# A change to a kernel

A Trainium2 kernel in raw Bass. Each change is traced through the code before it is run; then its result is given, and at the end why.

## The inputs

From the reference program:

~~~python
kernel_name = 'mk_xattn_ffn_d4_seqx_r4_4443a2'
~~~

The reference program's inputs, by name, type and shape:

~~~text
x: float32 [4, 512, 512]
ctx_512: float32 [4, 512, 128]
L0_xattn_W_k: float32 [128, 128]
L0_xattn_b_k: float32 [128]
L0_xattn_ln_gamma: float32 [512]
L0_xattn_ln_beta: float32 [512]
L0_ffn_w_gate_up: float32 [4096, 512]
L0_ffn_w_proj: float32 [512, 2048]
L1_xattn_Wq: float32 [512, 512]
L1_xattn_Wkv_expand: float32 [1024, 128]
L1_xattn_Wout: float32 [512, 512]
L1_ffn_Wg: float32 [512, 4]
L1_ffn_bg: float32 [4]
L1_ffn_W1: float32 [4, 512, 2048]
L1_ffn_W2: float32 [4, 2048, 512]
L2_ffn_router_weight: float32 [8, 512]
L2_ffn_gate_up_proj: float32 [8, 704, 512]
L2_ffn_down_proj: float32 [8, 512, 352]
L2_ffn_sh_gate_w: float32 [1408, 512]
L2_ffn_sh_up_w: float32 [1408, 512]
L2_ffn_sh_down_w: float32 [512, 1408]
L2_ffn_shared_gate_w: float32 [1, 512]
L3_ffn_wg: float32 [512, 8]
L3_ffn_w1: float32 [8, 256, 512]
L3_ffn_w2: float32 [8, 512, 256]
~~~

## The kernel

This version passes the check below. Parts that the changes do not touch are left out, as marked.

~~~python
from contextlib import ExitStack, contextmanager
import numpy as np
import concourse.bass as bass
from concourse import mybir
ALU = mybir.AluOpType
ACT = mybir.ActivationFunctionType
AX = mybir.AxisListType
F32 = mybir.dt.float32
F32R = mybir.dt.float32r
BF16 = mybir.dt.bfloat16
I32 = mybir.dt.int32
P = 128
B, S, D = 4, 512, 512
DC = D // P
TB = S // P
NT = B * TB
N = B * S
DMA = 16
EXPERTS1, CAP1 = 4, N // 4
EXPERTS2, TOP2 = 8, 2
BLOCK2 = 256
BLOCKS2 = (N * TOP2 + EXPERTS2 * (BLOCK2 - 1)) // BLOCK2
# ... lines 23 to 33 left out
        self.ident = self.sb(ctx, "ident", [P, P])
# ... lines 35 to 40 left out
    def sb(self, ctx, name, shape, dt=F32):
        return ctx.enter_context(self.nc.sbuf_tensor(name, shape, dt))
    def ps(self, ctx, name, shape, dt=F32):
# ... lines 44 to 46 left out
        self.used.update(sem.num for sem in made)
# ... lines 48 to 50 left out
        self.memory, self.block, self.psum = memory, block, psum
        self.banks = [psum[:, 512 * n:512 * (n + 1)] for n in range(8)]
    def tiles(self, n):
        return self.banks[n].rearrange("p (c q) -> p c q", q=P)
# ... lines 55 to 61 left out
        psum = k.ps(memory, f"psum{k.rooms}", [P, 8 * 512])
# ... lines 63 to 102 left out
        self.scale, self.result, self.quant = pair("scale", BF16), pair("result", BF16), pair("quant", BF16)
# ... lines 104 to 107 left out
        self.grouped, self.split, self.summed, self.scaled, self.step, self.worked, self.done, self.left, self.repeated = k.sems(
            ctx, "qz", "grouped split summed scaled step worked done left repeated")
# ... lines 110 to 133 left out
        mag, scale, step = self.mag[s][:, :], self.scale[s][:, :], self.step
# ... lines 135 to 166 left out
def stage_norm(k, nm, xT=None, tokens=None, rows=None, joined=None, beside=None, before=None, bank=0):
    with stage_room(k, joined) as room:
        ctx, block = room.memory, room.block
# ... lines 170 to 250 left out
        def _(act):
# ... lines 252 to 256 left out
            def apply(b, s):
                for u in range(TB):
# ... lines 259 to 264 left out
                    else:
                        dst = normed[u][:, :]
# ... lines 267 to 302 left out
def stage_ffn(k, nm, xT, stream, func, gated, units, unit_rows, unroll, weights_by_block=False, exact=False,
              scale=None, rms=False, store=None, beside=None, joined=None, xT_made=None,
# ... lines 305 to 313 left out
    with stage_room(k, joined) as room:
        ctx, block = room.memory, room.block
# ... lines 316 to 323 left out
        if rms:
            square = k.sb(ctx, f"{nm}_square", [P, S])
            sumsq = k.sb(ctx, f"{nm}_sumsq", [P, S])
            inv = k.sb(ctx, f"{nm}_inv", [P, TB])
# ... lines 328 to 358 left out
        def split_hi(act, landed, product, raw, hi, made, q, slot, landings, first=False):
# ... lines 360 to 363 left out
        def split_lo(dve, landed, product, raw, hi, lo, hi_made, made, q, slot, landings, first=False):
# ... lines 365 to 509 left out
        def _(dve):
            def take(b, unit, done):
                dve.wait_ge(out_product, CR + done)
                for t in range(TB):
# ... lines 514 to 518 left out
                    factor = inv[:, t:t + 1] if rms else scale(b * TB + t, unit)
# ... lines 520 to 527 left out
            def body(b, it, opening):
                for r in range(unroll):
# ... lines 530 to 541 left out
                    if rms:
                        first = opening and r == 0
                        dst = sumsq if first else square
# ... lines 545 to 576 left out
def stage_xattn0(k, xT, w_in, w_out, room, xT_made, probs):
    EPS = 1e-6 * S
    ctx, block = room.memory, room.block
# ... lines 580 to 587 left out
    minus_max, total, inv = (k.sb(ctx, f"x0_{n}", [P, TB]) for n in ("minus_max", "total", "inv"))
# ... lines 589 to 733 left out
def stage_attend(k, nm, q_g, k_g, v_g, groups, heads, hd, causal, factor, onto_x=False, beside=None, queries=None):
    H = heads
    SHARED_KV = H == 4
    W = P // 2 if SHARED_KV else P
# ... lines 738 to 740 left out
    USED = 3 * hd
    OW = P // H
    PAIRS = H * TB
    HALF = PAIRS // 2
    RING = 2 * H
    SLOTS = 4
    Q_OPS, K_OPS = 4, 6 if SHARED_KV else 3
    MASKED = -1e30
    if SHARED_KV:
        LAST, VALUES, MAX, RES, Q, K = 1, (5, 9, 13), (8, 11), 7, (3, 15), (12,)
    else:
        LAST, VALUES, MAX, RES, Q, K = 0, (2, 4, 6), (3, 4), 2, (1, 6), (5, 7)
    with stage_room(k) as room:
        ctx, block = room.memory, room.block
        def sb(name, shape, dt=F32):
            return k.sb(ctx, f"{nm}_{name}", shape, dt)
        arr = [sb(f"arr{r}", [P, TB, H, W], F32R) for r in range(SLOTS)]
        arr_k = sb("arr_k", [P, TB, 2, W], F32R)
        qT = [sb(f"qT{r}", [P, 2, S], F32R) for r in range(2)]
        qT_max = [sb(f"qT_max{r}", [P, 2, S], F32R) for r in range(2)]
        kT = [sb(f"kT{r}", [P, 2, S], F32R) for r in range(SLOTS)]
        vals = [sb(f"vals{r}", [P, TB, VH, OW]) for r in range(2)]
        probs = [sb(f"probs{n}", [P, S]) for n in range(RING)]
        resT = sb("resT", [P, S])
        maxima, inv = sb("maxima", [P, TB, H]), sb("inv", [P, TB, H])
# ... lines 766 to 769 left out
        score, scoreT, res, turn = room.banks[0:2], room.banks[2:4], room.banks[4], [room.tiles(n) for n in (5, 6)]
# ... lines 771 to 783 left out
        def is_first(s):
            return isinstance(s, int) and s == 0
# ... lines 786 to 797 left out
        def stack_group(pool, g, ring, first=False):
# ... lines 799 to 884 left out
        def _(pe):
# ... lines 886 to 897 left out
            def turn_max(ring, n):
                turn_into((n + 1) % 2, lambda t: stack(arr[ring], t, n)).then_inc(turned_max, 1)
# ... lines 900 to 919 left out
            def scores_T(g, ring, n):
                t, h = n // H, n % H
                lo = t * P if causal else 0
# ... lines 923 to 931 left out
            def results(g, ring, t, first=False):
# ... lines 933 to 936 left out
                lo = t * P if causal else 0
                for h in range(H):
                    n = t * H + h
                    pe.wait_ge(exped, 2 + PAIRS * g + n + 1)
                    pe.matmul(res[h * OW:(h + 1) * OW, lo:S], vals[ring % 2][:, t, h % VH, :], probs[n % RING][:, 0:S - lo],
                              start=(t == 0), stop=(t == TB - 1), tile_position=(0, h * OW), skip_group_check=True).then_inc(valued, 1)
# ... lines 943 to 962 left out
            pe.wait_ge(consts, CONSTS)
# ... lines 964 to 976 left out
            pe.wait_ge(maxed, 2 + 2 * PAIRS)
            def slot(s, ring, ahead, piece):
# ... lines 979 to 981 left out
                for n in range(PAIRS):
# ... lines 983 to 994 left out
                    if n == RES and not first:
                        pe.wait_ge(res_moved, s)
# ... lines 997 to 1006 left out
                    if n == MAX[1] and ahead >= 1:
                        if not first:
                            pe.wait_ge(finished, s)
# ... lines 1010 to 1022 left out
            pe.wait_ge(res_moved, groups)
            pe.wait_ge(finished, groups - 1)
# ... lines 1025 to 1028 left out
        def _(act):
            act.sem_inc(exped, 2)
            if SHARED_KV:
                act.wait_ge(keys_cleared, SLOTS)
            def move_q(g, ring, n):
                act.wait_ge(turned_q, 2 * g + n + 1)
                act.activation(qT[ring % 2][:, n, :], flat((n + 1) % 2), ACT.Copy).then_inc(moved_q, 1)
            def move_k(g, ring):
                act.wait_ge(turned_k0, g + 1)
                act.activation(kT[ring][0:W, 0, :], flat(1)[0:W, :], ACT.Copy).then_inc(moved_ka, 1)
            def move_max(g, ring, n):
                act.wait_ge(turned_max, 2 * g + n + 1)
                act.activation(qT_max[ring % 2][:, n, :], flat((n + 1) % 2), ACT.Copy).then_inc(moved_max, 1)
            def move_res(g):
                act.wait_ge(valued, RING + PAIRS * (g + 1))
                act.wait_ge(turned_res, g + 1)
                act.activation(resT[:, :], res[:, :], ACT.Copy).then_inc(res_moved, 1)
            for g in range(3):
                if g == 2:
                    for n in range(2):
                        move_max(0, 0, n)
                    act.wait_ge(scored, PAIRS)
# ... lines 1051 to 1053 left out
            def slot(s, ring, ahead, piece):
                one, three = (ring + 1) % SLOTS, (ring + 3) % SLOTS
                for n in range(PAIRS):
                    lo = n // H * P if causal else 0
                    act.wait_ge(scoredT, PAIRS * s + n + 1)
                    act.wait_ge(valued, PAIRS * s + n + 1)
                    act.activation(probs[n % RING][:, 0:S - lo], scoreT[n % 2][:, 0:S - lo], ACT.Exp, scale=factor).then_inc(exped, 1)
# ... lines 1061 to 1073 left out
        def _(dve):
            dve.sem_inc(maxed, 2)
            dve.sem_inc(added, 1)
            if SHARED_KV:
                dve.wait_ge(keys_cleared, SLOTS)
            dve.wait_ge(consts, CONSTS)
            def max_tile(g, n, first=False):
                h, t = n // TB, n % TB
                width = P * (t + 1) if causal else S
                dve.wait_ge(scored, PAIRS * g + n + 1)
                dve.tensor_reduce(maxima[:, t, h:h + 1], (score + scoreT)[n % (4 if first else 2)][:, 0:width], AX.X, ALU.max).then_inc(maxed, 1)
            def put_maxima(g, ring):
                hi, lo = arr[ring][:, :, :, USED], arr[ring][:, :, :, USED + 1]
                dve.wait_ge(maxed, 2 + PAIRS * (g + 1))
                dve.tensor_copy(hi, maxima[:, :, :]).then_inc(max_put, 1)
                dve.wait_ge(max_put, 2 * g + 1)
                dve.tensor_tensor(lo, maxima[:, :, :], hi.bitcast(F32), ALU.subtract).then_inc(max_put, 1)
                dve.wait_ge(max_put, 2 * g + 2)
            def move_k(g, ring):
                dve.wait_ge(turned_k0 if SHARED_KV else turned_k1, g + 1)
                rows = slice(W, P) if SHARED_KV else slice(0, P)
                dve.tensor_copy(kT[ring][rows, 1, :], flat(1)[rows, :]).then_inc(moved_kb, 1)
            def keep_values(g, ring):
                dst = vals[ring % 2][:, :, :, 0:hd].rearrange("p t h d -> p (t h) d")
                dve.tensor_copy(dst, per_head(v_g, g)).then_inc(vals_kept, 1)
            def finish(g):
                dve.wait_ge(turned_res, g + 2)
                r = turn[0][:, :, :].rearrange("p t (h o) -> p t h o", h=H)
                dve.reciprocal(inv[:, :, :], r[:, :, :, hd]).then_inc(inv_made, 1)
# ... lines 1103 to 1105 left out
                dst = result[:, :, :].rearrange("p t (h d) -> p t h d", h=H) if onto_x else q_g[:, bass.ds(g, 1), :, :].rearrange("p o t (h d) -> p (o t) h d", h=H)
                dve.tensor_tensor(dst, r[:, :, :, 0:hd], inv[:, :, :].rearrange("p t (h o) -> p t h o", o=1).to_broadcast([P, TB, H, hd]),
                                  ALU.mult).then_inc(finished, 1)
            keep_values(0, 0)
            move_k(0, 0)
            for n in range(PAIRS):
# ... lines 1112 to 1114 left out
            for n in range(PAIRS):
                max_tile(1, n, True)
            move_k(2, 2)
            def slot(s, ring, ahead, piece):
                one, two, three = ((ring + d) % SLOTS for d in (1, 2, 3))
                if ahead >= 1:
                    put_maxima(s + 1, one)
                for n in range(PAIRS):
                    if ahead >= 2:
                        max_tile(s + 2, n)
                    if n == RES + 1:
                        if not is_first(s):
                            finish(s - 1)
                            dve.wait_ge(valued, RING + PAIRS * s)
                        if ahead >= 1:
                            keep_values(s + 1, one)
                    if n == min(K[-1] + 1, PAIRS - 1) and ahead >= 3:
# ... lines 1132 to 1138 stand in the diff
    PAIRS = H * TB
    SETS = PAIRS // 2
    RING, SLOTS = 2 * H, 4
    OW = P // H
# ... lines 1143 to 1149 stand in the diff
            return k.sb(ctx, f"{nm}_{name}", shape, dt)
        xT = [sb(f"xT_{part}", [P, DC, N], F32R) for part in ("hi", "lo")]
        qT = [sb(f"qT{r}", [P, 2, S], F32R) for r in range(SLOTS)]
        kT = [sb(f"kT{r}", [P, S], F32R) for r in range(SLOTS)]
# ... lines 1154 to 1168 stand in the diff
            with engine.Fori(0, ROUNDS) as j:
                for r in range(ROUND):
                    slot(ROUND * j + r + 1, r + 1, j, SLOTS)
            for s in range(ROUND * ROUNDS + 1, GROUPS):
                slot(s, s - ROUND * ROUNDS, ROUNDS, GROUPS - 1 - s)
        def is_first(s):
            return isinstance(s, int) and s == 0
        def use(place, j):
            return (ROUND // SLOTS) * j + place // SLOTS
        def batch_piece(place, j):
            return j + place // ROUND, place % ROUND
        def head_tile(n):
# ... lines 1181 to 1194 stand in the diff
        def spill(sp, b):
            sp.wait_ge(made, before + TB * (b + 1))
            part = slice(b * S, (b + 1) * S)
            for dst, src in zip((q_hi, q_lo), xT):
                sp.dma_start(dst.rearrange("(c p) t -> p c t", p=P)[:, :, part], src[:, :, part].bitcast(F32)).then_inc(spilled, DMA)
        @block.sync
        def _(sp):
            sp.wait_ge(cleared, SLOTS)
            def load(place, j):
                b, n = batch_piece(place, j)
                r, tokens = place % SLOTS, bass.ds(b * S, S)
                for par in range(2):
                    for i, src in enumerate((q_hi, q_lo, q_hi)):
                        at = HALF * par + HD * i
                        rows = src[n * H * HD:(n + 1) * H * HD, tokens].rearrange("(jj par d) t -> par d jj t", jj=2, par=2)
                        sp.dma_start(qT[r][at:at + HD, :, :].bitcast(F32), rows[par]).then_inc(landed[r], DMA)
# ... lines 1211 to 1239 stand in the diff
            pe.sem_inc(valued, RING)
            pe.sem_inc(turned_res, 1)
            def scores(g, place, j, n):
                jj, par, t = head_tile(n)
                r, m = place % SLOTS, n // 2
                if n == 0:
                    pe.wait_ge(landed[r], LOADS * DMA * (use(place, j) + 1))
                if n % 2 == 0:
                    pe.wait_ge(maxed, SETS * g + m + 1)
                mm = pe.matmul(score[m % 2][:, 512 * (n % 2):512 * (n % 2) + S], qT[r][half(par, USED), jj, t * P:(t + 1) * P],
                               kT[r][half(par, USED), :], start=True, stop=True)
                if n % 2 == 1:
                    mm.then_inc(scored, 1)
            def scores_T(g, place, j, n):
# ... lines 1254 to 1261 stand in the diff
                    pe.wait_ge(vals_kept, g + 1)
                    if not is_first(g):
                        pe.wait_ge(res_moved, g)
                for h in range(H):
                    n = t * H + h
# ... lines 1267 to 1288 stand in the diff
                    scores_T(s, place, j, n)
                    if ahead >= 2:
                        scores(s + 2, place + 2, j, n)
                    if n == LAST and not first:
# ... lines 1293 to 1337 stand in the diff
        def _(dve):
# ... lines 1339 to 1358 stand in the diff
                dve.reciprocal(inv[:, :, :], r[:, :, :, HD]).then_inc(inv_made, 1)
                dve.wait_ge(inv_made, g + 1)
                dve.wait_ge(added, g + 1)
                dve.tensor_tensor(result[:, :, :].rearrange("p t (h d) -> p t h d", h=H), r[:, :, :, 0:HD],
                                  inv[:, :, :].rearrange("p t (h o) -> p t h o", o=1).to_broadcast([P, TB, H, HD]), ALU.mult).then_inc(finished, 1)
            for m in range(SETS):
                max_set(0, m)
            split_maxima(0, 0)
            for m in range(SETS):
                max_set(1, m)
            def slot(s, place, j, ahead):
                if ahead >= 1:
                    split_maxima(s + 1, place + 1)
                for m in range(SETS):
                    if ahead >= 2:
                        max_set(s + 2, m)
                    if m == (RES + 1) // 2 and not is_first(s):
                        finish(s - 1)
            all_slots(dve, slot)
            finish(GROUPS - 1)
        @block.gpsimd
        def _(pool):
            def keep_values(g, place):
                if not (isinstance(g, int) and g < 2):
                    pool.wait_ge(valued, RING + PAIRS * (g - 1))
                src = ctx_g[:, bass.ds(g, 1), :, :].rearrange("p o t d -> p (o t) d")
                pool.tensor_copy(vals[place % 2][:, :, 0:HD], src).then_inc(vals_kept, 1)
            def add(g, place, j):
                b, n = batch_piece(place, j)
# ... lines 1388 to 1394 stand in the diff
                    keep_values(s + 1, place + 1)
                if not is_first(s):
                    add(s - 1, place - 1, j)
            all_slots(pool, slot)
            add(GROUPS - 1, GROUPS - 1 - ROUND * ROUNDS, ROUNDS)
def stage_project(k, nm, q_g, weights, onto_x, joined=None, rows_made=None, between=None):
    PIECES = q_g.shape[1] // B
    with stage_room(k, joined) as room:
        ctx, block = room.memory, room.block
        raw, w_hi, w_lo = k.sb(ctx, f"{nm}_raw", [P, DC, D]), k.sb(ctx, f"{nm}_w_hi", [P, DC, D], F32R), k.sb(ctx, f"{nm}_w_lo", [P, DC, D], F32R)
        fed = [k.sb(ctx, f"{nm}_fed{s}", [P, D]) for s in range(2)]
        hi = [k.sb(ctx, f"{nm}_hi{s}", [P, DC, P], F32R) for s in range(2)]
        lo = [k.sb(ctx, f"{nm}_lo{s}", [P, DC, P], F32R) for s in range(2)]
        gap = k.sb(ctx, f"{nm}_gap", [P, TB])
        turned_ps, out = [room.tiles(s) for s in range(2)], room.banks[2:4]
# ... lines 1410 to 1417 left out
        def _(act):
            act.wait_ge(landed, DMA)
            act.activation(w_hi[:, :, :], raw[:, :, :], ACT.Copy).then_inc(w_hi_made, 1)
# ... lines 1421 to 1437 left out
        def _(pe):
            pe.sem_inc(turned, 2)
            def turn(b, t):
# ... lines 1441 to 1469 left out
        def _(act):
            act.sem_inc(product, 2)
            with act.Fori(0, B) as b:
                for t in range(TB):
                    act.wait_ge(turned, 2 + TB * b + t + 1)
                    act.wait_ge(product, TB * b + t + 1)
                    act.activation(hi[t % 2][:, :, :], turned_ps[t % 2][:, :, :], ACT.Copy).then_inc(hi_made, 1)
# ... lines 1477 to 1502 left out
def stage_keys_values(k, nm, ctxT, weights, k_g, v_g, k_hi, k_lo, joined=None):
    PIECES = k_g.shape[1] // B
    with stage_room(k, joined) as room:
        ctx, block = room.memory, room.block
        w_raw, w_hi, w_lo = k.sb(ctx, f"{nm}_raw", [P, 2 * D]), k.sb(ctx, f"{nm}_w_hi", [P, 2 * D], F32R), k.sb(ctx, f"{nm}_w_lo", [P, 2 * D], F32R)
        c_raw = k.sb(ctx, f"{nm}_c", [P, N + S])
        c_hi, c_lo = ([k.sb(ctx, f"{nm}_c_{n}{s}", [P, S], F32R) for s in range(2)] for n in ("hi", "lo"))
# ... lines 1510 to 1520 left out
        def _(sp):
            sp.dma_start(w_raw[:, :], weights).then_inc(w_landed, DMA)
            sp.dma_start(c_raw[:, 0:N], ctxT).then_inc(c_landed, DMA)
            sp.dma_start(c_raw[:, N:N + S], ctxT[:, 0:S]).then_inc(c_landed, DMA)
            for s in range(2):
                sp.sem_inc(kept[s], 2 * DMA)
            def batch(b, s):
                sp.wait_ge(c_lo_made, b + 1)
                for dst, src in ((k_hi, c_hi), (k_lo, c_lo)):
                    sp.dma_start(dst[:, bass.ds(b * S, S)], src[s][:, :].bitcast(F32)).then_inc(kept[s], DMA)
# ... lines 1531 to 1547 left out
        def _(act):
            act.sem_inc(k_taken, 2)
            act.wait_ge(w_landed, DMA)
            act.activation(w_hi[:, :], w_raw[:, :], ACT.Copy).then_inc(w_hi_made, 1)
            act.wait_ge(c_landed, 2 * DMA)
            act.sem_inc(product, 2 * TB)
            def split(b, s, uses):
                act.wait_ge(kept[s], 2 * DMA * (uses + 1))
                act.wait_ge(product, TB * b + TB)
                act.activation(c_hi[s][:, :], c_raw[:, bass.ds(b * S, S)], ACT.Copy).then_inc(c_hi_made, 1)
            def batch(b, s, j):
                split(b + 1, 1 - s, j + s)
                for t in range(TB):
                    act.wait_ge(product, 2 * TB + TB * b + t + 1)
                    act.activation(place(k_g, b, t), out[0][t % 2][:, :].rearrange("p (n f) -> p n f", n=PIECES), ACT.Copy).then_inc(k_taken, 1)
# ... lines 1563 to 1567 left out
        def _(dve):
# ... lines 1569 to 1571 left out
            def split(b, s):
# ... lines 1573 to 1581 left out
def stage_route(k, nm, xT, weights, experts, top, probs, choice=None, bias=None, gates=0, straight=False, joined=None,
                xT_made=None, early=None):
    E, R = experts, experts + (1 if gates else 0)
    with stage_room(k, joined) as room:
        ctx, block = room.memory, room.block
# ... lines 1587 to 1592 left out
        top1, total, inv = (k.sb(ctx, f"{nm}_{n}", [P, NT]) for n in ("top1", "total", "inv"))
        columns_ps, turned_ps = room.banks[0][0:R, :], room.tiles(1)
        zeroed, landed, w_hi_made, w_lo_made, product, columns_made, turned, taken, compared, step, exped = k.sems(
# ... lines 1596 to 1698 left out
def emit_picks(dve, step, n, choice, top, keeps, slot, probs, number, tiles, last, slots, homes, factors):
    picked, part, has, at, none = tiles
# ... lines 1701 to 1723 left out
def stage_capacity(k, nm, probs, choice, top, slots, homes, factors):
    nc = k.nc
    E, CAP = EXPERTS1, CAP1
    LAST = E * CAP
    WAYS, ROUNDS = 7, 10
    with ExitStack() as ctx:
        score = k.sb(ctx, f"{nm}_score", [P, E, NT])
# ... lines 1731 to 1735 left out
        best, room = k.sb(ctx, f"{nm}_best", [P, E]), k.sb(ctx, f"{nm}_room", [P, E])
        above, tied, kept, before, place, fits, ones = (k.sb(ctx, f"{nm}_{n}", [P, E, NT]) for n in (
            "above", "tied", "kept", "before", "place", "fits", "ones"))
# ... lines 1739 to 1741 left out
        number, has, at, none = (k.sb(ctx, f"{nm}_{n}", [P, NT]) for n in ("number", "has", "at", "none"))
# ... lines 1743 to 1838 left out
def stage_spread(k, nm, probs, choice, top, slots, homes, factors, table, joined=None):
    E, C = EXPERTS2, len(HID2)
    LAST = BLOCKS2 * BLOCK2
    SHIFT = BLOCK2.bit_length() - 1
    with stage_room(k, joined) as room:
        ctx, block = room.memory, room.block
        chosen, before, place, ones, slot_e = (k.sb(ctx, f"{nm}_{n}", [P, E, NT]) for n in ("chosen", "before", "place", "ones", "slot_e"))
# ... lines 1846 to 1848 left out
        number, has, at, none = (k.sb(ctx, f"{nm}_{n}", [P, NT]) for n in ("number", "has", "at", "none"))
        block_f, row_f = k.sb(ctx, f"{nm}_block_f", [P, BLOCKS2]), k.sb(ctx, f"{nm}_row_f", [P, C])
        needs, through, start = (k.sb(ctx, f"{nm}_{n}", [P, E]) for n in ("needs", "through", "start"))
# ... lines 1852 to 1918 left out
def emit_dispatch(pool, rows, slots, top, gathered, last, sent, after=()):
# ... lines 1920 to 1926 left out
def stage_turn(k, nm, rows, xT, joined, rows_made):
    U = 4
    with stage_room(k, joined) as room:
        ctx, block = room.memory, room.block
# ... lines 1931 to 1934 left out
        tiles = rows.rearrange("(t p) d -> t p d", p=P)
# ... lines 1936 to 2001 left out
def stage_experts(k, nm, stream, table, gathered, y, func, fetched, scratch):
    nc = k.nc
    C, BT = len(HID2), BLOCK2 // P
    W1 = 2 * D
    with ExitStack() as ctx:
# ... lines 2007 to 2014 left out
        rows, out = (cut(BT * D).rearrange("p (t d) -> p t d", t=BT) for _ in range(2))
# ... lines 2016 to 2036 left out
        def _(sp):
            sp.sem_inc(turned, 1)
            sp.dma_start(rows[:, :, :], rows_of(gathered, 0)).then_inc(rows_landed, DMA)
            with sp.Fori(0, BLOCKS2) as b:
                sp.wait_ge(turned, b + 2)
                sp.dma_start(rows[:, :, :], rows_of(gathered, b + 1)).then_inc(rows_landed, DMA)
            sp.wait_ge(rows_landed, (BLOCKS2 + 1) * DMA)
        @block.tensor
        def _(pe):
            pe.sem_inc(hid_product, C)
            pe.sem_inc(out_product, C)
            def turn(b):
# ... lines 2049 to 2094 left out
        def _(act):
            act.sem_inc(out_made, BT)
            def split(b, c):
# ... lines 2098 to 2100 left out
                act.activation(w_hi[c][:, 0:W1], raw[c][:, 0:W1], ACT.Copy).then_inc(w1_hi_made, 1)
                act.wait_ge(out_product, g + 1)
                act.activation(w_hi[c][:, W1:W1 + D], raw[c][:, W1:W1 + D], ACT.Copy).then_inc(w2_hi_made, 1)
            def tokens(b):
                act.wait_ge(turned, b + 2)
                act.wait_ge(hid_product, C * b + C)
                for t in range(BT):
                    act.activation(x_hi[:, :, t * P:(t + 1) * P], turned_ps[t][:, :, :], ACT.Copy).then_inc(x_hi_made, 1)
            def take(b, first):
# ... lines 2110 to 2112 left out
                for t in range(BT):
                    act.activation(out[:, t, :], out_ps[t][:, :], ACT.Copy).then_inc(out_made, 1)
                act.wait_ge(out_made, BT * b + 2 * BT)
                act.dma_start(rows_of(y, b), out[:, :, :]).then_inc(stored, DMA)
            def body(b, last, position):
                if position > 0:
                    take(b - 1, position == 1)
                for c in range(C):
# ... lines 2121 to 2123 left out
                    act.activation(gate[c][0:n, :], hid_ps[c][0:n, 0:BLOCK2], func).then_inc(activated, 1)
# ... lines 2125 to 2128 left out
                    act.activation(hid_hi[c][0:n, :], hid[c][0:n, :], ACT.Copy).then_inc(hid_hi_made, 1)
# ... lines 2130 to 2142 left out
            act.wait_ge(stored, BLOCKS2 * DMA)
        @block.vector
        def _(dve):
            dve.sem_inc(hid_made, C)
            dve.sem_inc(x_lo_made, BT)
            def split(b, c):
# ... lines 2149 to 2159 left out
            def body(b, last):
                for c in range(C):
                    g, n = b * C + c, HID2[c]
                    dve.wait_ge(activated, g + 1)
                    dve.tensor_tensor(hid[c][0:n, :], gate[c][0:n, :], hid_ps[c][0:n, BLOCK2:2 * BLOCK2], ALU.mult).then_inc(hid_made, 1)
# ... lines 2165 to 2174 left out
            split(0, 1)
            tokens(0)
            body(0, False)
            with dve.Fori(1, BLOCKS2 - 1) as b:
                body(b, False)
            body(BLOCKS2 - 1, True)
def stage_store(k, out):
    with ExitStack() as ctx:
# ... lines 2183 to 2185 left out
        def _(sp):
            out_rows = out.rearrange("b (t p) d -> p (b t) d", p=P)
            for b in range(B):
                tiles = slice(b * TB, (b + 1) * TB)
                sp.dma_start(out_rows[:, tiles, :], k.x[:, tiles, :]).then_inc(stored, DMA)
            sp.wait_ge(stored, B * DMA)
GROUPS = B * 8
HEAD1, HEAD2 = 32, 16
EXPERTS3 = 8
SHARED = 4
def of_batch(t_g, b, t):
    return t_g[:, :, t, :].rearrange("p (n b) f -> p n b f", b=B)[:, :, bass.ds(b, 1), :].rearrange("p n o f -> p (n o) f")
# ... lines 2198 to 2204 stand in the diff
            return [k.sb(ctx, f"{nm}_{part}", [P, DC, N], F32R) for part in ("xT_hi", "xT_lo")]
        early = program.enter_context(ExitStack())
        zeros = k.sb(early, "zeros", [P, D])
        slots_cleared = program.enter_context(nc.semaphore("slots_cleared"))
        def clear_slots(sp):
            for name in ("gathered1", "gathered2"):
                rows = scratch[name].rearrange("(t p) d -> p t d", p=P)
                sp.dma_start(rows, zeros[:, :].rearrange("p (o d) -> p o d", o=1).to_broadcast([P, rows.shape[1], D])).then_inc(slots_cleared, DMA)
            sp.dma_start(scratch["answers1"][N:N + 1, :], zeros[0:1, :]).then_inc(slots_cleared, DMA)
            sp.wait_ge(slots_cleared, 3 * DMA)
        stage_load(k, zeros)
        with ExitStack() as ctx:
            xT = transposed(ctx, "a0")
            with stage_room(k) as room:
                made, buffers, _ = stage_norm(k, "n0", xT=xT, joined=room)
                stage_xattn0(k, xT, dram["stream0"], scratch["quantized"], room, made, buffers)
        with ExitStack() as ctx:
            xT = transposed(ctx, "f0")
            with stage_room(k) as room:
                made, buffers, _ = stage_norm(k, "n1", xT=xT, joined=room)
                stage_ffn(k, "ffn0", xT, scratch["quantized"], ACT.Silu, True, 1, [P] * 16, 2, exact=True, rms=True, joined=room,
# ... lines 2226 to 2238 left out
        ctx_g = k.sb(program, "ctx_g", [P, GROUPS, TB, HEAD2])
        fetched = program.enter_context(nc.semaphore("ctx_fetched"))
        def fetch_ctx(sp):
            sp.dma_start(ctx_g[:, :, :, :], dram["ctx_g"]).then_inc(fetched, DMA)
            sp.wait_ge(fetched, DMA)
        homes1, factors1 = k.sb(program, "f1_homes", [P, 2, NT], I32), k.sb(program, "f1_factors", [P, 2, NT])
        with ExitStack() as ctx:
            slots = k.sb(ctx, "f1_slots", [P, 2, NT], I32)
            with ExitStack() as rows_ctx:
                rows = k.sb(rows_ctx, "f1_rows", [P, NT, D])
                probs, choice = (k.sb(rows_ctx, f"f1_{n}", [P, NT, EXPERTS1]) for n in ("probs", "choice"))
# ... lines 2250 to 2257 left out
                answers = scratch["answers1"][0:N, :].rearrange("(t p) d -> t p d", p=P)
                with stage_room(k) as room:
                    xT_made = []
                    def turn(start):
                        start()
                        xT_made.extend(stage_turn(k, "tn1", scratch["gathered1"], xT, room, (k.dispatched[0], 2 * NT * DMA)))
                    stage_ffn(k, "ffn1", xT, dram["stream1"], ACT.Gelu, False, 1, [P] * 16, 2, weights_by_block=True, joined=room,
                              between=turn, xT_made=xT_made, store=lambda t: dram_row(answers, t),
                              beside=lambda pool: emit_dispatch(pool, rows, slots, 2, scratch["gathered1"], N, k.dispatched[0]))
        stage_clear(k)
        with ExitStack() as ctx:
            def combine_and_norm(room, xT):
                combiner = Combiner(k, room.memory, "cmb1", scratch["answers1"], homes1, factors1, 2, k.collected[0])
                @room.block.gpsimd
                def _(pool):
                    combiner.gather(pool, range(2))
                def gather_beside(pool, b):
                    if b + 2 < B:
                        combiner.gather(pool, range(b + 2, b + 3))
                return stage_norm(k, "n4", xT=xT, joined=room, beside=gather_beside, before=combiner.add_batch, bank=TB)
            for layer in (2, 3):
                def queries(room, xT):
# ... lines 2280 to 2286 stand in the diff
                        rows = flat_q[:, :].rearrange("p (t d) -> p t d", t=NT)
                        slots, homes = (k.sb(q_ctx, f"f2_{n}", [P, TOP2, NT], I32) for n in ("slots", "homes"))
                        factors = k.sb(q_ctx, "f2_factors", [P, TOP2, NT])
                        table = k.sb(q_ctx, "f2_table", [P, BLOCKS2, len(HID2)], I32)
                        with ExitStack() as xT_ctx:
                            xT = transposed(xT_ctx, "f2")
                            weight = k.sb(xT_ctx, "f2_weight", [P, NT, EXPERTS2 + SHARED])
                            choice = k.sb(xT_ctx, "f2_choice", [P, NT, EXPERTS2])
                            flat2 = weight[:, :, :].rearrange("p t e -> p (t e)")
                            with stage_room(k) as room:
                                made, buffers, copied = stage_norm(k, "n5", xT=xT, rows=rows, joined=room)
# ... lines 2298 to 2302 left out
                                def dispatch(pool):
                                    emit_dispatch(pool, rows, slots, TOP2, scratch["gathered2"], BLOCKS2 * BLOCK2, k.dispatched[1],
# ... lines 2305 to 2307 left out
                                stage_ffn(k, "ffn2a", xT, dram["shared2a"], ACT.Silu, True, SHARED // 2, HID2, 6, joined=room, xT_made=made,
                                          buffers=buffers, scale=lambda t, unit: flat2[:, bass.ds(t * (EXPERTS2 + SHARED) + EXPERTS2 + unit, 1)],
                                          between=route, beside=dispatch, buffers_free=copied)
                            stage_experts(k, "exp2", stream2, table, scratch["gathered2"], scratch["answers2"], ACT.Silu, k.fetched, flat_q)
                            with stage_room(k) as room:
# ... lines 2313 to 2322 left out
                                stage_ffn(k, "ffn2b", xT, dram["shared2b"], ACT.Silu, True, SHARED // 2, HID2, 6, joined=room,
                                          scale=lambda t, unit: flat2[:, bass.ds(t * (EXPERTS2 + SHARED) + EXPERTS2 + SHARED // 2 + unit, 1)],
                                          beside=combiner.gather, beside_vector=combine)
                        stage_clear(k)
                    else:
                        with ExitStack() as xT_ctx:
# ... lines 2329 to 2331 left out
                            with stage_room(k) as room:
                                made, buffers, _ = stage_norm(k, "n7", xT=xT, joined=room)
                                stage_ffn(k, "ffn3", xT, dram["stream3"], ACT.Relu, False, EXPERTS3, [P, P], 2, joined=room, xT_made=made, buffers=buffers,
                                          between=lambda start: stage_route(k, "rt3", xT, dram["router3"], EXPERTS3, 4, weight, straight=True,
                                                                            joined=room, xT_made=made, early=start),
                                          scale=lambda t, unit: flat3[:, bass.ds(t * EXPERTS3 + unit, 1)])
# ... lines 2338 to 2386 left out
~~~

## The check

Each version is built for the chip and then run in the instruction-level simulator with its race detector on. The run must end, and the outputs must be finite and agree with the reference within bounds. A version can fail by a data race, a semaphore race, a deadlock, NaN or inf, wrong values, a read of memory that it has not written, or a refusal by the build. The simulator fills memory that was never written with NaN and refuses most reads of bytes that still belong to an earlier tile.

## Change 1, to the kernel above

~~~diff
--- before.py
+++ after.py
@@ -1132,7 +1132,7 @@
                         move_k(s + 3, three)
             all_slots(dve, slot)
             finish(groups - 1)
-def stage_attend_shared(k, nm, ctx_g, q_hi, q_lo, k_hi, k_lo, factor, queries):
+def stage_attend_shared(k, nm, ctx_g, q_hi, q_lo, k_hi, k_lo, tops, factor, queries):
     HD, H, PARTS = HEAD2, 4, 3
     USED = PARTS * HD
     HALF = P // 2
@@ -1143,7 +1143,8 @@
     ROUND = GROUPS // B
     ROUNDS = (GROUPS - 1 - SLOTS) // ROUND
     LOADS, PUTS = 2 * PARTS * 2, H
-    LAST, VALUES, MAX, RES = 1, (5, 9, 13), 5, 9
+    LAST, VALUES, MOVE, RES = 2, (6, 10, 14), 2, 7
+    TURNS = 3
     with stage_room(k) as room:
         ctx, block = room.memory, room.block
         def sb(name, shape, dt=F32):
@@ -1154,15 +1155,16 @@
         vals = [sb(f"vals{r}", [P, TB, OW]) for r in range(2)]
         probs = [sb(f"probs{n}", [P, S]) for n in range(RING)]
         resT = sb("resT", [P, S])
-        maxima, inv = sb("maxima", [P, TB, H]), sb("inv", [P, TB, H])
-        split = [sb(f"split{r}", [P, TB, P // 2, 2], F32R) for r in range(2)]
-        maxT = [sb(f"maxT{r}", [2 * H, S]) for r in range(2)]
+        maxima, inv = sb("maxima", [P, H, TB]), sb("inv", [P, TB, H])
+        split = sb("split", [P, H, 2, TB], F32R)
+        across = [sb(f"across{r}", [P, 2 * H * TB]) for r in range(2)]
         result = sb("result", [P, TB, H * HD])
-        score, scoreT, res, turn = [room.psum[:, 1024 * m:1024 * m + 1024] for m in range(2)], room.banks[4:6], room.banks[6], room.tiles(7)
+        score, scoreT, res = [room.psum[:, 1024 * m:1024 * m + 1024] for m in range(2)], room.banks[4:4 + TURNS], room.banks[7]
+        turn = room.tiles(4 + (RES + 1) % TURNS)
         landed, put = ([k.sems(ctx, nm, f"{n}{r}")[0] for r in range(SLOTS)] for n in ("landed", "put"))
-        (cleared, consts, spilled, scored, maxed, max_split, turned_max, max_moved, scoredT, exped, valued, vals_kept, res_moved, turned_res,
+        (cleared, consts, spilled, scored, maxed, max_split, max_turned, max_out, scoredT, exped, valued, vals_kept, res_moved, turned_res,
          inv_made, finished, added) = k.sems(
-            ctx, nm, "cleared consts spilled scored maxed max_split turned_max max_moved scoredT exped valued vals_kept res_moved turned_res "
+            ctx, nm, "cleared consts spilled scored maxed max_split max_turned max_out scoredT exped valued vals_kept res_moved turned_res "
             "inv_made finished added")
         def all_slots(engine, slot):
             slot(0, 0, 0, SLOTS)
@@ -1181,14 +1183,15 @@
             return n // (PAIRS // 2), 1 - n % 2, n % (PAIRS // 2) // 2
         def half(par, count):
             return slice(HALF * par, HALF * par + count)
+        def turn_of(n):
+            return (n if n <= RES else n + 1) % TURNS
         @block.vector
         def _(dve):
             for r in range(SLOTS):
                 dve.memset(kT[r][:, :].bitcast(F32), -1.0).then_inc(cleared, 1)
             for r in range(2):
                 dve.memset(vals[r][:, :, :], 0.0).then_inc(consts, 1)
-                dve.memset(split[r][:, :, :, :].bitcast(F32), 0.0).then_inc(consts, 1)
-            dve.wait_ge(consts, 4)
+            dve.wait_ge(consts, 2)
             for r in range(2):
                 dve.memset(vals[r][:, :, HD:HD + 1], 1.0).then_inc(consts, 1)
         made, before = queries(room, xT)
@@ -1211,29 +1214,36 @@
                     for i, src in enumerate((k_hi, k_hi, k_lo)):
                         at = HALF * par + HD * i
                         sp.dma_start(kT[r][at:at + HD, :].bitcast(F32), src[n * HD:(n + 1) * HD, tokens]).then_inc(landed[r], DMA)
-            def put_max(place, j, g):
+            def send_max(place, g):
+                sp.wait_ge(max_turned, g + 1)
+                sp.dma_start(tops[place % SLOTS, :, :], across[place % 2][:, :]).then_inc(max_out, DMA)
+            def put_max(place, g):
                 r = place % SLOTS
-                sp.wait_ge(max_moved, g + 1)
+                sp.wait_ge(max_out, DMA * (g + 1))
+                rows = tops[r, :, :].rearrange("(b h o t) i -> h o t b i", b=TB, h=H, o=2)
                 for jj in range(2):
                     for par in range(2):
                         at = HALF * par + USED
-                        row0 = 2 * (2 * jj + 1 - par)
-                        sp.dma_start(qT[r][at:at + 2, jj, :].bitcast(F32), maxT[place % 2][row0:row0 + 2, :]).then_inc(put[r], DMA)
+                        dst = qT[r][at:at + 2, jj, :].bitcast(F32).rearrange("o (t b i) -> o t b i", t=TB, b=TB)
+                        sp.dma_start(dst, rows[2 * jj + 1 - par]).then_inc(put[r], DMA)
             spill(sp, 0)
             sp.wait_ge(spilled, 2 * DMA)
             for g in range(SLOTS - 1):
                 load(g, 0)
             for b in range(1, B):
                 spill(sp, b)
-            put_max(0, 0, 0)
+            send_max(0, 0)
+            put_max(0, 0)
             sp.wait_ge(spilled, 2 * B * DMA)
             def slot(s, place, j, ahead):
+                if ahead >= 1:
+                    send_max(place + 1, s + 1)
                 if ahead >= 3:
                     if not is_first(s):
                         sp.wait_ge(scoredT, PAIRS * s)
                     load(place + 3, j)
                 if ahead >= 1:
-                    put_max(place + 1, j, s + 1)
+                    put_max(place + 1, s + 1)
             all_slots(sp, slot)
         @block.tensor
         def _(pe):
@@ -1254,8 +1264,13 @@
                 t, h, r = n // H, n % H, place % SLOTS
                 if n == 0:
                     pe.wait_ge(put[r], PUTS * DMA * (use(place, j) + 1))
-                pe.wait_ge(exped, PAIRS * g + n + 1)
-                pe.matmul(scoreT[n % 2][:, :], kT[r][half(h % 2, USED + 2), t * P:(t + 1) * P], qT[r][half(h % 2, USED + 2), h // 2, :],
+                if n < 2:
+                    pe.wait_ge(exped, PAIRS * g + n + 1)
+                elif n > 2:
+                    pe.wait_ge(exped, PAIRS * g + (n + 1 if RES < n < RES + TURNS else n))
+                if n == RES + TURNS and not is_first(g):
+                    pe.wait_ge(finished, g + 1)
+                pe.matmul(scoreT[turn_of(n)][:, :], kT[r][half(h % 2, USED + 2), t * P:(t + 1) * P], qT[r][half(h % 2, USED + 2), h // 2, :],
                           start=True, stop=True).then_inc(scoredT, 1)
             def results(g, place, t):
                 if t == 0:
@@ -1267,22 +1282,16 @@
                     pe.wait_ge(exped, 2 + PAIRS * g + n + 1)
                     pe.matmul(res[h * OW:(h + 1) * OW, :], vals[place % 2][:, t, :], probs[n % RING][:, :],
                               start=(t == 0), stop=(t == TB - 1), tile_position=(0, h * OW), skip_group_check=True).then_inc(valued, 1)
-            def turn_max(g, place):
-                pe.wait_ge(max_split, 2 * (g + 1))
-                for t in range(TB):
-                    mm = pe.transpose(turn[:, t, :], split[place % 2][:, t, :, :].rearrange("p c o -> p (c o)").bitcast(F32), k.ident[:, :])
-                mm.then_inc(turned_max, 1)
             def turn_results():
                 for t in range(TB):
                     mm = pe.transpose(turn[:, t, :], resT[:, t * P:(t + 1) * P], k.ident[:, :])
                 mm.then_inc(turned_res, 1)
-            pe.wait_ge(consts, 6)
+            pe.wait_ge(consts, 4)
             for g in range(2):
                 for n in range(PAIRS):
                     scores(g, g, 0, n)
-                    if g == 1 and n == MAX:
+                    if g == 1 and n == 0:
                         pe.wait_ge(made, before + N // P)
-                        turn_max(0, 0)
             def slot(s, place, j, ahead):
                 first = is_first(s)
                 for n in range(PAIRS):
@@ -1293,45 +1302,28 @@
                         results(s - 1, place + 3, TB - 1)
                     if n in VALUES:
                         results(s, place, VALUES.index(n))
-                    if n == MAX and ahead >= 1:
-                        pe.wait_ge(max_moved, s + 1)
-                        if not first:
-                            pe.wait_ge(finished, s)
-                        turn_max(s + 1, place + 1)
                     if n == RES and not first:
                         pe.wait_ge(res_moved, s)
-                        if ahead >= 1:
-                            pe.wait_ge(max_moved, s + 2)
-                        else:
-                            pe.wait_ge(finished, s)
+                        pe.wait_ge(exped, PAIRS * s + n + 1)
                         turn_results()
             all_slots(pe, slot)
             results(GROUPS - 1, GROUPS - 1, TB - 1)
             pe.wait_ge(res_moved, GROUPS)
-            pe.wait_ge(finished, GROUPS)
             turn_results()
         @block.scalar
         def _(act):
             act.sem_inc(exped, 2)
-            def move_max(g, place, j):
-                act.wait_ge(turned_max, g + 1)
-                if not (isinstance(g, int) and g < 2):
-                    act.wait_ge(put[(place + 2) % SLOTS], PUTS * DMA * (use(place - 2, j) + 1))
-                act.activation(maxT[place % 2][:, :], turn[0:2 * H, :, :].rearrange("p t q -> p (t q)"), ACT.Copy).then_inc(max_moved, 1)
             def move_res(g):
                 act.wait_ge(valued, RING + PAIRS * (g + 1))
                 act.wait_ge(turned_res, g + 1)
                 act.activation(resT[:, :], res[:, :], ACT.Copy).then_inc(res_moved, 1)
-            move_max(0, 0, 0)
             def slot(s, place, j, ahead):
                 for n in range(PAIRS):
                     act.wait_ge(scoredT, PAIRS * s + n + 1)
                     act.wait_ge(valued, PAIRS * s + n + 1)
-                    act.activation(probs[n % RING][:, :], scoreT[n % 2][:, :], ACT.Exp, scale=factor).then_inc(exped, 1)
-                    if n == LAST + 1 and not is_first(s):
+                    act.activation(probs[n % RING][:, :], scoreT[turn_of(n)][:, :], ACT.Exp, scale=factor).then_inc(exped, 1)
+                    if n == MOVE and not is_first(s):
                         move_res(s - 1)
-                    if n == MAX + 1 and ahead >= 1:
-                        move_max(s + 1, place + 1, j)
             all_slots(act, slot)
             move_res(GROUPS - 1)
         @block.vector
@@ -1339,20 +1331,23 @@
             dve.sem_inc(maxed, 2)
             dve.sem_inc(added, 1)
             dve.sem_inc(finished, 1)
-            dve.wait_ge(consts, 6)
+            dve.wait_ge(consts, 4)
             def max_set(g, m):
                 jj, _, t = head_tile(2 * m)
                 dve.wait_ge(scored, SETS * g + m + 1)
-                dve.tensor_reduce(maxima[:, t, 2 * jj:2 * jj + 2], score[m % 2].rearrange("p (h s) -> p h s", h=2), AX.X, ALU.max).then_inc(maxed, 1)
+                dve.tensor_reduce(maxima[:, 2 * jj:2 * jj + 2, t], score[m % 2].rearrange("p (h s) -> p h s", h=2), AX.X, ALU.max).then_inc(maxed, 1)
             def split_maxima(g, place):
-                hi, lo = split[place % 2][:, :, 0:H, 0], split[place % 2][:, :, 0:H, 1]
+                hi, lo = split[:, :, 0, :], split[:, :, 1, :]
                 dve.wait_ge(maxed, 2 + SETS * (g + 1))
-                if not (isinstance(g, int) and g < 2):
-                    dve.wait_ge(turned_max, g - 1)
+                if not (isinstance(g, int) and g < 1):
+                    dve.wait_ge(max_turned, g)
                 dve.tensor_copy(hi, maxima[:, :, :]).then_inc(max_split, 1)
                 dve.wait_ge(max_split, 2 * g + 1)
                 dve.tensor_tensor(lo, maxima[:, :, :], hi.bitcast(F32), ALU.subtract).then_inc(max_split, 1)
                 dve.wait_ge(max_split, 2 * g + 2)
+                if not (isinstance(g, int) and g < 2):
+                    dve.wait_ge(max_out, DMA * (g - 1))
+                dve.transpose(across[place % 2][:, :], split[:, :, :, :].rearrange("p h o t -> p (h o t)").bitcast(F32)).then_inc(max_turned, 1)
             def finish(g):
                 dve.wait_ge(turned_res, g + 2)
                 r = turn[:, :, :].rearrange("p t (h o) -> p t h o", h=H)
@@ -1388,7 +1383,7 @@
                 pool.wait_ge(finished, g + 2)
                 xt = k.x[:, bass.ds(b * TB, TB), n * H * HD:(n + 1) * H * HD]
                 pool.tensor_tensor(xt, xt, result[:, :, :], ALU.add).then_inc(added, 1)
-            pool.wait_ge(consts, 6)
+            pool.wait_ge(consts, 4)
             keep_values(0, 0)
             def slot(s, place, j, ahead):
                 if ahead >= 1:
@@ -2198,7 +2193,7 @@
 def build_program(nc, dram, out):
     scratch = {name: nc.dram_tensor(name, shape, F32, kind="Internal").ap() for name, shape in (
         ("quantized", (D * 4 // P + 2, P, 3 * D)), ("gathered1", (N, D)), ("answers1", (N + 1, D)),
-        ("q_hi", (D, N)), ("q_lo", (D, N)), ("k_hi", (P, N)), ("k_lo", (P, N)), ("gathered2", ((BLOCKS2 + 1) * BLOCK2, D)), ("answers2", (BLOCKS2 * BLOCK2, D)))}
+        ("q_hi", (D, N)), ("q_lo", (D, N)), ("k_hi", (P, N)), ("k_lo", (P, N)), ("tops", (4, P, 32)), ("gathered2", ((BLOCKS2 + 1) * BLOCK2, D)), ("answers2", (BLOCKS2 * BLOCK2, D)))}
     with ExitStack() as program:
         k = Kernel(nc, program, dram)
         def transposed(ctx, nm):
@@ -2280,7 +2275,7 @@
                     (low, _), _, _ = combine_and_norm(room, xT) if layer == 2 else stage_norm(k, "n6", xT=xT, joined=room, bank=TB)
                     return low, TB
                 stage_attend_shared(k, f"at{layer}", ctx_g, scratch["q_hi"], scratch["q_lo"], scratch["k_hi"], scratch["k_lo"],
-                                    1.0 / np.sqrt(HEAD2), queries)
+                                    scratch["tops"], 1.0 / np.sqrt(HEAD2), queries)
                 with ExitStack() as q_ctx:
                     flat_q = k.sb(q_ctx, f"a{layer}_q", [P, NT * D]) if layer == 2 else None
                     if layer == 2:
~~~

### Trace

1. Hunks in order.
- Signature gains `tops`. LAST, VALUES and RES change; MOVE and TURNS=3 are new.
- `maxima` becomes [P,H,TB]. `split` is one [P,4,2,4] tile, `across` is two [P,32] tiles, and `maxT` goes. scoreT takes banks 4-6, res bank 7, and turn shares bank 6. Semaphores max_turned and max_out are new.
- `turn_of` is added. The split memsets go, so consts ends at 4.
- SP: `send_max` goes to DRAM, `put_max` comes from DRAM.
- PE: new scores_T waits; turn_max removed; made wait moved.
- ACT: move_max removed, move_res at n=2.
- DVE: split_maxima ends with a transpose.
- Pool consts becomes 4. DRAM `tops` is (4,128,32). The call passes it.

2. Constants. Two zero memsets of vals, a wait for 2, then two memsets of 1.0 make 4, and the waits of PE, DVE and pool all read 4. Did split need its zeros? It now has 4·2·4 = 32 columns, all written by the hi copy and the lo subtract before the transpose. SBUF use falls.

3. Layout. Column c = 8h+4o+t. The Trainium skill's VectorE page says the DVE transposes 32×32 blocks independently, so across[32b+c, i] = split[32b+i, c]. `"(b h o t) i -> h o t b i"` with 4·4·2·4 = 128 rows recovers exactly that. The destination is column 128t+32b+i of partition at+o, which is token 32b+i of tile t. Heads: max_set writes columns 2jj (par=1) and 2jj+1 (par=0), matching `rows[2 * jj + 1 - par]`. Partitions 48 and 49 of each half are the rows USED, USED+1 that scores_T reads against kT's -1.0 fill. Values are right.

4. Operand legality. Transpose input and output are both fp32 [128,32] in SBUF. Each put DMA has shape [2,4,4,32] on both sides, with partitions only in dim 0 and a contiguous last run of 128 B. Is a four-dimension DMA refused by the builder? No printed line or skill page says so; this stays a residual risk.

5. scoreT ring. turn_of gives n=0..7 → 0,1,2,0,1,2,0,1; turn_results takes 2; n=8..15 → 0,1,2,0,1,2,0,1. exped starts at 2, so after exp n of group g it is 16g+n+3.
- n=0 reuses bank 4 from the previous n=14: needs 16g+1, waits 16g+1. n=1 reuses the previous n=15: needs 16g+2, waits that. n=2 reuses the previous n=13, covered by n=1's wait.
- n=3 needs exp 0: 16g+3, waits 16g+n. The same holds for 4 to 7.
- turn_results needs exp 5: 16g+8; the line waits `PAIRS * s + n + 1` with n=7, which is 8.
- n=8 needs exp 6: 9, waits n+1=9. n=9 needs exp 7: 10, waits 10.
- n=10 overwrites turn: waits finished ≥ g+1. finished starts at 1, so this is finish(g-1). For group 0 there was no turn, and the wait of 10 covers exp 5.
- n=11 needs exp 8: 11, waits 11; 12 to 15 likewise.
No PSUM bank is rewritten under a reader.

6. Last turn_results: bank 6 was last used by n=13 of group 31. results(31,3) already waited for all exps, and n=10 of slot 31 waited finished ≥ 32. The dropped `finished, GROUPS` wait is therefore covered.

7. Can PE at n=10 and DVE block each other? finish(s-1) comes after max_set(s+2,4), which needs scores n=8,9. PE issues these before n=10. Scores n=8 needs maxed ≥ 8(s+2)+5, i.e. sets 0..2. finish waits turned_res ≥ s+1, reached at n=7. It also waits added ≥ s, from pool slot s-1. The chain advances.

8. ACT and probs ring. exp n=4 waits valued 16s+5, so probs use 12 of the previous group must be consumed; results(s-1,3) is issued at PE n=2. move_res at n=2 waits 8+16s, the same results. results(s,0) at n=6 waits res_moved ≥ s, set after ACT's n=2. exps 8..11 need results(s,0) at n=6; exps 12..15 need results(s,1) at n=10, which needs only exps 4..7. scores_T 15 waits exp 12. No cycle.

9. DVE buffers. split is rewritten after max_turned ≥ g, the previous transpose. maxima is rewritten after max_split 2g+2. The lo and the transpose each follow a max_split wait, which the skill's warning about same-engine reads demands. across[g%2] was read by send g-2; `max_out, DMA * (g - 1)` is exactly its full count.

10. Could max_out mix two sends? SP issues send g+1 only after put_max(g) waited 16(g+1), so one send is in flight. The DMA page's warning about shared semaphores is met: only one send is in flight at a time, and every threshold is a full count.

11. tops slots. send_max(s+1) overwrites the slot read by put_max(s-3). At slot s-1 SP waited scoredT ≥ 16(s-1), so scores_T(s-3) ran, and it had waited its put. In the tail, s=30 writes group 31's slot; the last such wait is at s=28, scoredT ≥ 448, covering group 27. That is the group needed. The same waits protect qT rows 48 and 49 in put_max.

12. SP order. At slot s, send waits max_turned s+2, from DVE slot s's start, which needs scores(s+1) of PE slot s-1. load(s+3) waits scoredT 16s. PE slot s needs put(s) and load(s+2), both from SP slot s-1. DVE slot s needs send s-1, from SP slot s-2. Startup: send_max(0) follows the spills, which wait on norm, and norm needs nothing from this stage. No deadlock.

13. Norm shares the room with bank=4, so banks 4-7 must be released first. The made wait moves to g=1, n=0, before any scores_T; the first bank 4-7 write follows it in PE order. Norm's own lines are left out, but the count is unchanged.

14. Removed waits: those on max_moved and turned_max guarded maxT, the shared turn tile and split, all replaced above. The put wait in move_max guarded maxT only.

15. Weighing. No fault is found. The riskiest new access is the shared bank 6, closed by `pe.wait_ge(exped, PAIRS * s + n + 1)` and `pe.wait_ge(finished, g + 1)`. Next is the four-dimension put DMA, where only a builder refusal would hurt. The forecast is a pass.

Verdict before the run: it passes the check (chance of passing: 77 in 100).

### Result

The version passed the check. It also gave the right result on a Trainium2 chip.

## Why change 1 passed

A near version failed with a data race:

~~~text
PsumBankConflict: PSUM bank conflict (core 0): PE WRITE(psum8) and the earlier Activation READ(psum8) both use PSUM bank 4, partitions 0-31, and nothing orders them: the earlier instruction is Activation instruction #1177 and engine PE is only synchronized with Activation instructions through #1176.
Prior Instruction I-10869 : ACT Activation wait:S[at2_valued]>=7 out=[dt.float32@at2_probs6_set:[[512, 128], [1, 512]]] in=[dt.float32@psum8_set+2048:[[4096, 128], [1, 512]], 0, 0.25, 0] func=ActivationFunctionType.Exp  update:S[at2_exped]++1
[cut]
~~~

From that version to this one:

~~~diff
--- before.py
+++ after.py
@@ -1268,5 +1268,5 @@
                     pe.wait_ge(exped, PAIRS * g + n + 1)
                 elif n > 2:
-                    pe.wait_ge(exped, PAIRS * g + n)
+                    pe.wait_ge(exped, PAIRS * g + (n + 1 if RES < n < RES + TURNS else n))
                 if n == RES + TURNS and not is_first(g):
                     pe.wait_ge(finished, g + 1)
~~~

The change runs `scoreT` over three banks and lets the turned results borrow one of them, so the bank order shifts at n=8: `return (n if n <= RES else n + 1) % TURNS` with RES = 7. From n=3 to 7 a bank's last reader is exp n-3. At n=8 (bank 4, last read by exp 6) and n=9 (bank 5, exp 7) it is exp n-2. `exped` starts at 2, so exp m of group g brings it to 16g+m+3: n=8 needs 16g+9 and n=9 needs 16g+10.

The line `n + 1 if RES < n < RES + TURNS else n` waits for exactly those values. The near version waited only for `PAIRS * g + n`, 16g+8 at n=8, which exp 5 already satisfies.

Its message fits: the reader is an Exp on bank 4 into `probs6`, with `valued>=7`, hence exp 6 of group 0, and PE is synchronized one Activation instruction short of it. The PE write is likely `scores_T` n=8; the message does not print that instruction.

The rule comes from the PSUM skill page and the message: two engines must not touch one bank and quadrant at once. The counts come from the code. From n=11 the distance is three again; at n=10, `pe.wait_ge(finished, g + 1)` covers the turned results.

The trace in hindsight. The forecast was right. Step 5 decided it: it recounts each bank's last reader and finds "n=8 needs exp 6: 9, waits n+1=9", a count by which the near version fell short. Step 15 ranks shared bank 6 as the riskiest access, while the near run broke at bank 4; step 5 had closed both. Step 4's doubt, whether the four-dimension put DMA is refused, is settled by the build and the chip run. Step 13, and in step 12 "norm needs nothing from this stage", rested on left-out norm lines; the pass agrees with them but does not show them.

To carry over. When a ring of PSUM banks gives one bank to another use partway round, list for each write the instruction that last read that bank and recount the semaphore value there. The reuse distance changes around the skip, so a wait that is right elsewhere in the ring can be one short.
